# Interleaving of the last query-weight splits, the key turns and the mask step in the first phase of the LoRA plus cross-attention kernel

A Trainium2 kernel in raw Bass, reviewed for correctness before it was run.

## The reference

~~~python
import numpy as np
import jax
import jax.numpy as jnp
def _softmax(x, axis=-1):
    return jax.nn.softmax(x, axis=axis)
def _gelu(x):
    return jax.nn.gelu(x, approximate=True)
def _silu(x):
    return jax.nn.silu(x)
def _sigmoid(x):
    return jax.nn.sigmoid(x)
def _layernorm(x, axis=-1, eps=1e-05):
    m = jnp.mean(x, axis=axis, keepdims=True)
    v = jnp.var(x, axis=axis, keepdims=True)
    return (x - m) / jnp.sqrt(v + eps)
def _scatter_add(tgt, idx, src, axis=0):
    return tgt.at[idx].add(src)
def _segment_sum(src, seg, n):
    return jax.ops.segment_sum(src, seg, n)
kernel_name = 'mk_xattn_seq_d2_seqx_r4_de951d'
def setup_inputs(seed: int=0):
    np.random.seed(seed)
    _w = jnp.asarray
    def _rec_inputs():
        import jax
        import jax.numpy as jnp
        _rk = jax.random.key(seed)
        x = -0.000125 + 0.9999 * jax.random.normal(jax.random.fold_in(_rk, 1), (4, 512, 1024), jnp.float32)
        _lenS = 512 - jax.random.randint(jax.random.fold_in(_rk, 7), (4,), 0, max(1, 512 // 4) + 1, jnp.int32)
        _lenS2 = 64 - jax.random.randint(jax.random.fold_in(_rk, 8), (4,), 0, max(1, 64 // 4) + 1, jnp.int32)
        _ctx_4096P = jax.random.normal(jax.random.fold_in(_rk, 11), (4, 16, 1024), jnp.float32)
        _ctx_4096c = jax.random.dirichlet(jax.random.fold_in(_rk, 511), 0.3 * jnp.ones((16,), jnp.float32), (4, 64))
        _ctx_4096t = jnp.einsum('bsk,bkd->bsd', _ctx_4096c, _ctx_4096P)
        _ctx_4096t = _ctx_4096t * jax.lax.rsqrt(jnp.mean(jnp.square(_ctx_4096t)) + 1e-12) * 0.953939
        ctx_4096 = 3.56107e-06 + 0.0156241 * (_ctx_4096t + 0.3 * jax.random.normal(jax.random.fold_in(_rk, 611), (4, 64, 1024), jnp.float32))
        _validS = jnp.arange(512)[None, :] < _lenS[:, None]
        _validS2 = jnp.arange(64)[None, :] < _lenS2[:, None]
        _causal = jnp.tril(jnp.ones((512, 512), dtype=bool))
        mask_BxS2_ik0 = jnp.where(jnp.broadcast_to(_validS2[:, :], (4, 64)), 0, 1).astype(jnp.int32)
        return (x, ctx_4096, mask_BxS2_ik0)
    x, ctx_4096, mask_BxS2_ik0 = _rec_inputs()
    def _L0_xattn_setup():
        import jax, jax.numpy as jnp
        import numpy as np
        R = 64
        SCALING = 32.0 / R
        key = jax.random.key(seed)
        k1, k2, k3, k4 = jax.random.split(key, 4)
        B, S, H, NA, NB = (4, 512, 1024, 4, 8)
        x = jax.random.normal(k1, (B, S, H), dtype=jnp.float32)
        lora_A = jax.random.normal(k2, (NA, R, H), dtype=jnp.float32) * (1.0 / np.sqrt(H))
        lora_B = jax.random.normal(k3, (NB, H, R), dtype=jnp.float32) * (1.0 / np.sqrt(R))
        router_W = jax.random.normal(k4, (NB, H), dtype=jnp.float32) * (1.0 / np.sqrt(H))
        router_b = jnp.zeros((NB,), dtype=jnp.float32)
        return {'x': x, 'lora_A': lora_A, 'lora_B': lora_B, 'router_W': router_W, 'router_b': router_b}
    _L0_xattn_all = _L0_xattn_setup()
    _L0_xattn_in = {k: v for k, v in _L0_xattn_all.items() if k in ('lora_B', 'router_W', 'router_b')}
    del _L0_xattn_all
    def _L1_xattn_setup():
        import jax, jax.numpy as jnp
        import numpy as np
        H = 1024
        NH = 32
        HD = H // NH
        key = jax.random.key(seed)
        ks = jax.random.split(key, 12)
        B, L, V = (2, 256, 256)
        s = 1.0 / np.sqrt(H)
        return {'hidden_states': jax.random.normal(ks[0], (B, L, H), jnp.float32), 'vision_features': jax.random.normal(ks[1], (B, V, H), jnp.float32), 'attention_mask': jax.random.randint(ks[2], (B, V), 0, 2, jnp.int32), 'Wq': jax.random.normal(ks[3], (H, H), jnp.float32) * s, 'bq': jnp.zeros((H,), jnp.float32), 'Wk': jax.random.normal(ks[4], (H, H), jnp.float32) * s, 'bk': jnp.zeros((H,), jnp.float32), 'Wv': jax.random.normal(ks[5], (H, H), jnp.float32) * s, 'bv': jnp.zeros((H,), jnp.float32), 'Wo': jax.random.normal(ks[6], (H, H), jnp.float32) * s, 'bo': jnp.zeros((H,), jnp.float32), 'ln_g': jnp.ones((H,), jnp.float32), 'ln_b': jnp.zeros((H,), jnp.float32)}
    _L1_xattn_all = _L1_xattn_setup()
    _L1_xattn_in = {k: v for k, v in _L1_xattn_all.items() if k in ('Wq', 'bq', 'Wk', 'bk', 'Wv', 'bv', 'Wo', 'bo', 'ln_g', 'ln_b')}
    del _L1_xattn_all
    return {'x': x, 'ctx_4096': ctx_4096, 'mask_BxS2_ik0': mask_BxS2_ik0, 'L0_xattn_lora_B': _L0_xattn_in['lora_B'], 'L0_xattn_router_W': _L0_xattn_in['router_W'], 'L0_xattn_router_b': _L0_xattn_in['router_b'], 'L1_xattn_Wq': _L1_xattn_in['Wq'], 'L1_xattn_bq': _L1_xattn_in['bq'], 'L1_xattn_Wk': _L1_xattn_in['Wk'], 'L1_xattn_bk': _L1_xattn_in['bk'], 'L1_xattn_Wv': _L1_xattn_in['Wv'], 'L1_xattn_bv': _L1_xattn_in['bv'], 'L1_xattn_Wo': _L1_xattn_in['Wo'], 'L1_xattn_bo': _L1_xattn_in['bo'], 'L1_xattn_ln_g': _L1_xattn_in['ln_g'], 'L1_xattn_ln_b': _L1_xattn_in['ln_b']}
def reference(x, ctx_4096, mask_BxS2_ik0, L0_xattn_lora_B, L0_xattn_router_W, L0_xattn_router_b, L1_xattn_Wq, L1_xattn_bq, L1_xattn_Wk, L1_xattn_bk, L1_xattn_Wv, L1_xattn_bv, L1_xattn_Wo, L1_xattn_bo, L1_xattn_ln_g, L1_xattn_ln_b):
    import jax
    import jax.numpy as jnp
    def _L0_xattn_ref(x, lora_A, lora_B, router_W, router_b):
        import jax, jax.numpy as jnp
        import numpy as np
        R = 64
        SCALING = 32.0 / R
        logits = jnp.einsum('bsh,nh->bsn', x, router_W) + router_b
        w = jax.nn.softmax(logits, axis=-1)
        a_sum = jnp.einsum('bsh,arh->bsr', x, lora_A)
        y = jnp.einsum('bsr,nhr->bsnh', a_sum, lora_B)
        upd = jnp.einsum('bsn,bsnh->bsh', w, y)
        out = x + SCALING * upd
        return jnp.nan_to_num(out, nan=0.0, posinf=10000.0, neginf=-10000.0)
    def _L1_xattn_ref(hidden_states, vision_features, attention_mask, Wq, bq, Wk, bk, Wv, bv, Wo, bo, ln_g, ln_b):
        import jax, jax.numpy as jnp
        import numpy as np
        H = 1024
        NH = 32
        HD = H // NH
        B, L, _ = hidden_states.shape
        Vn = vision_features.shape[1]
        Q = (hidden_states @ Wq.T + bq).reshape(B, L, NH, HD)
        K = (vision_features @ Wk.T + bk).reshape(B, Vn, NH, HD)
        Vv = (vision_features @ Wv.T + bv).reshape(B, Vn, NH, HD)
        scores = jnp.einsum('blhd,bvhd->bhlv', Q, K) / np.sqrt(HD).astype(np.float32)
        mask = (attention_mask != 0)[:, None, None, :]
        scores = jnp.where(mask, scores, -jnp.inf)
        attn = jax.nn.softmax(scores, axis=-1)
        ctx = jnp.einsum('bhlv,bvhd->blhd', attn, Vv).reshape(B, L, H)
        attn_out = ctx @ Wo.T + bo
        x = hidden_states + attn_out
        mu = jnp.mean(x, axis=-1, keepdims=True)
        var = jnp.mean(jnp.square(x - mu), axis=-1, keepdims=True)
        return (x - mu) / jnp.sqrt(var + 1e-05) * ln_g + ln_b
    x = _L0_xattn_ref(x, ctx_4096, L0_xattn_lora_B, L0_xattn_router_W, L0_xattn_router_b)
    x = _L1_xattn_ref(x, ctx_4096, mask_BxS2_ik0, L1_xattn_Wq, L1_xattn_bq, L1_xattn_Wk, L1_xattn_bk, L1_xattn_Wv, L1_xattn_bv, L1_xattn_Wo, L1_xattn_bo, L1_xattn_ln_g, L1_xattn_ln_b)
    return x
_drawn_inputs = setup_inputs
def setup_inputs(seed=0):
    import zlib
    import numpy as np
    out = dict(_drawn_inputs(seed))
    spreads = {'L0_xattn_router_b': (0.0, 0.567),
     'L1_xattn_bq': (0.0, 0.8),
     'L1_xattn_bk': (0.0, 0.8),
     'L1_xattn_bv': (0.0, 0.1),
     'L1_xattn_bo': (0.0, 0.1),
     'L1_xattn_ln_g': (1.0, 0.2),
     'L1_xattn_ln_b': (0.0, 0.1)}
    factors = {'L1_xattn_Wq': 8.0, 'L1_xattn_Wk': 8.0, 'L1_xattn_Wv': 6.226}
    for name, (base, spread) in spreads.items():
        noise = np.random.default_rng([zlib.crc32(name.encode()), seed]).standard_normal(out[name].shape)
        drawn = base * np.exp(spread * noise) if base else spread * noise
        out[name] = jnp.asarray(drawn.astype(out[name].dtype))
    for name, factor in factors.items():
        out[name] = (out[name] * factor).astype(out[name].dtype)
    return out
~~~

## The kernel before

This version deadlocked:

~~~text
DeadlockException: Deadlock detected!
simulate(): machine quiescent with 14 timeline(s) still parked — deadlock:
  core 0 I-1489: parked on SemWait { wait: SyncWait { sync_type: semaphore, id: 122, ant_name: Some("kvlo_done"), wait_mode: sem_ge_imm, wait_value: Some(8), wait_reg: None }, receive_overhead_ns: 12 }
  core 0 I-266: parked on SemWait { wait: SyncWait { sync_type: semaphore, id: 122, ant_name: Some("kvlo_done"), wait_mode: sem_ge_imm, wait_value: Some(8), wait_reg: None }, receive_overhead_ns: 0 }
  core 0 I-5457: parked on SemWait { wait: SyncWait { sync_type: semaphore, id: 111, ant_name: Some("stage_hi"), wait_mode: sem_ge_imm, wait_value: Some(28), wait_reg: None }, receive_overhead_ns: 7 }
  core 0 I-5459: parked on DeviceAcquire { device: Engine { engine: DVE, component: WAIT_STAGE }, role: OTHER, parts: DeviceParts { mask: 65535, mode: 0 } }
  core 0 I-5461: parked on DeviceAcquire { device: Engine { engine: DVE, component: WAIT_STAGE }, role: OTHER, parts: DeviceParts { mask: 65535, mode: 0 } }
  core 0 I-5463: parked on DeviceAcquire { device: Engine { engine: DVE, component: WAIT_STAGE }, role: OTHER, parts: DeviceParts { mask: 65535, mode: 0 } }
  core 0 I-5465: parked on DeviceAcquire { device: Engine { engine: DVE, component: WAIT_STAGE }, role: OTHER, parts: DeviceParts { mask: 65535, mode: 0 } }
  core 0 I-5466: parked on DeviceAcquire { device: Engine { engine: DVE, component: WAIT_STAGE }, role: OTHER, parts: DeviceParts { mask: 65535, mode: 0 } }
[cut]
~~~

Parts that the change does not touch are left out, as marked.

~~~python
from contextlib import ExitStack
import concourse.bass as bass
from concourse import mybir
F32 = mybir.dt.float32
F32R = mybir.dt.float32r
I32 = mybir.dt.int32
U8 = mybir.dt.uint8
ALU = mybir.AluOpType
ACT = mybir.ActivationFunctionType
AX_X = mybir.AxisListType.X
P = 128
NB = 4
TOK = 512
TT = TOK // P
H = 1024
HALF = H // 2
KC = H // P
NH = 32
HD = H // NH
HPC = P // HD
V = 64
R = 64
NR = 8
RC = NR * R // P
LOG = R + NR
SCALE = float(HD) ** -0.5
LORA_SCALE = 32.0 / R
FAR = 3.0e38
EPS = 1e-5
WARM = 22
U = 256
TU = U // P
UNITS = NB * TOK // U
CHUNKS = UNITS * KC
TILES = NB * TOK // P
GROUPS = 2 * TILES
STEPS = CHUNKS + 22
ACT_HEADS = 4
EXPS = ACT_HEADS + 1
BASE = 6144
AT_W_HI = BASE
AT_W_LO = AT_W_HI + 32768
AT_ACT = AT_W_LO + 32768
AT_B = AT_ACT + 32768
AT_X = AT_B + 32768
AT_U = AT_X + 16384
AT_U_SB = AT_U + 16384
AT_SIGN = AT_U_SB + 4096
AT_FINITE = AT_SIGN + 8192
AT_H_T = AT_FINITE + 1024
AT_HN = AT_H_T + 6144
AT_QS = AT_HN + 4096
AT_STAGE = AT_QS + 8192
AT_A_RHS = AT_STAGE + 16384
AT_BO = AT_A_RHS + 2304
AT_WO_SB = AT_BO + 4096
Q_FIRST = (0, 1, 3, 4, 5, 6, 7, 2)
SEQ = ([("K", k) for k in range(7)] + [("B", k) for k in range(RC)] + [("K", 7)]
       + [("V", k) for k in range(KC)] + [("Q", k) for k in Q_FIRST])
PLACE = {what: n for n, what in enumerate(SEQ)}
def slot_of(what, k):
    return k if what == "Q" else 5 + (k if what == "K" else KC + k) % 3
def first_phase():
    def split(what, *ks):
        return [("split", PLACE[what, k]) for k in ks]
    def up(i, c, *between):
        return ([("rows", i, c - 2)] if c >= 2 else []) + [("update", i, c)] + list(between) + [("select", i, c)]
    out = [("context_in", 0)] + split("K", 0) + [("context_in", 1)] + split("K", 1) + [("keys", 0)] + split("K", 2)
    out += [("adapter",), ("keys", 1)] + split("K", 3) + [("keys", 2)] + split("K", 4) + [("keys", 3)] + split("K", 5, 6)
    out += split("B", 0, 1) + [("route", 0)] + split("B", 2, 3) + [("keys", 4)] + split("K", 7) + [("keys", 5)]
    out += [("expand", 0, 0)] + split("V", 0) + [("keys", 6), ("keys", 7), ("keys_out",), ("expand", 0, 1)] + split("V", 1, 2)
    for c in range(KC):
        out += [("values", c)]
        if c == KC - 1:
            out += [("values_out",)] + split("Q", 3) + up(0, c)
        else:
            out += up(0, c, *(split("V", c + 3) if c + 3 < KC else split("Q", c + 3 - KC)))
    for i in range(NB):
        for n, k in enumerate(Q_FIRST if i == 0 else range(KC)):
            out += [("query", i, 0, k)]
            if i == 0 and n + 3 < KC:
                out += split("Q", Q_FIRST[n + 3])
            if n < 2:
                out += [("rows", i, 6 + n), ("flush", i, 6 + n)]
                if i == NB - 1 and n == 1:
                    return out
            if i == 0 and 1 <= n < 5:
                out += [("turn", n - 1)]
            if i == 0 and n == 5:
                out += [("mask",)]
            if n == (5 if i == 0 else 2):
                out += [("route", i + 1)]
            if n >= 6:
                out += [("expand", i + 1, n - 6)]
            if i in (1, 2):
                out += [("output_weight", KC * (i - 1) + n)]
        out += [("query_out", i, 0)]
        for k in range(KC):
            out += [("query", i, 1, k)] + ([("query_out", i, 1)] if k == KC - 1 else []) + up(i + 1, k)
def second_phase():
    left = {s: [("query", NB - 1, 0, s + 2)] for s in range(6)}
    left[5] += [("query_out", NB - 1, 0)]
    for n in range(8):
        pair, k = n // 4, n % 4
        left[6 + n] = [("pair", pair, 2 * k), ("pair", pair, 2 * k + 1)] + ([("pair_out", pair)] if k == 3 else [])
    out = []
    for s in range(STEPS):
        out += left.get(s, []) + [("step", s)]
    return out
def run(stages):
    for what, *index in first_phase() + [("zero",)] + second_phase():
        if what in stages:
            stages[what](*index)
def live(n, total):
    return 0 <= n < total
def wait(eng, sem, value):
    if value > 0:
        eng.wait_ge(sem, value)
def output_group(s):
    p, c = s // KC, s % KC
    return (4 * (p - 1), c % 2) if c >= 6 else (4 * (p - 2) + 1 + c // 2, c % 2)
def xattn_kernel(nc, xT, ctxT, mask, BT, rWT, rb, WqT, bq, WkT, bk, WvT, bv, WoT, bo, ln_g, ln_b, out):
    x_v = xT.rearrange("b (k p) t -> b k p t", p=P)
    w_v = {n: w.rearrange("(k p) n -> k p n", p=P) for n, w in
           (("Q", WqT), ("K", WkT), ("V", WvT), ("O", WoT), ("B", BT))}
    ctx_v = ctxT.rearrange("(k p) v -> p k v", p=P)
    h_d = nc.dram_tensor("h_rows", (NB, TOK, H), F32, kind="Internal").ap()
    q_d = nc.dram_tensor("q_cols", (NB, KC, P, 2, TOK), F32, kind="Internal").ap()
    k_d = nc.dram_tensor("keys", (2, NB, P, KC, V), F32, kind="Internal").ap()
    v_d = nc.dram_tensor("values", (2, NB * V, H), F32, kind="Internal").ap()
    o_d = nc.dram_tensor("output_weights", (2, KC, P, H), F32, kind="Internal").ap()
    h_cols = h_d.rearrange("b (t p) (c n) -> b c p t n", p=P, n=P)
    h_tiles = h_d.rearrange("b (t p) n -> (b t) p n", p=P)
    v_heads = v_d.rearrange("l (b v) (c g s d) -> l b g s v c d", v=V, g=2, s=2, d=HD)
    out_v = out.rearrange("b (t p) n -> (b t) p n", p=P)
    with ExitStack() as ctx:
        def sb(name, shape, dt=F32):
            return ctx.enter_context(nc.sbuf_tensor(name, shape, dt))
        def at(name, shape, offset, dt=F32):
            return nc.alloc_sbuf_tensor_at(name, shape, dt, offset=offset)
        def sem(name):
            return ctx.enter_context(nc.semaphore(name))
        ident = sb("ident", [P, P])
        bq_c = sb("bq_c", [P, KC])
        bv_c = sb("bv_c", [P, KC])
        eps_c = sb("eps_c", [P, 1])
        mask_f = sb("mask_f", [P, NB, V])
        n_set = sb("n_set", [P, NB])
        n_inv = sb("n_inv", [P, NB])
        rb_b = sb("rb_b", [P, NR])
        a_sb = sb("a_sb", [P, TT, R])
        lg = sb("lg", [P, TT, NR])
        lg_max = sb("lg_max", [P, TT])
        lg_sum = sb("lg_sum", [P, TT])
        lg_inv = sb("lg_inv", [P, TT])
        w_sb = sb("w_sb", [P, TT, NR])
        s_min = [sb(f"s_min{k}", [P, TU * HPC]) for k in range(2)]
        s_sum = [sb(f"s_sum{k}", [P, TU * HPC]) for k in range(2)]
        s_inv = [sb(f"s_inv{k}", [P, TU * HPC]) for k in range(2)]
        stats = sb("stats", [P, 2, 6])
        mv = sb("mv", [P, 2])
        log_var = sb("log_var", [P, 1])
        guess = sb("guess", [P, 1])
        nudge = sb("nudge", [P, 1])
        rstd = sb("rstd", [P, 1])
        offset = sb("offset", [P, 1])
        assert nc.sbuf_base <= BASE
        w_hi = at("w_hi", [P, KC, H], AT_W_HI, F32R)
        w_lo = at("w_lo", [P, KC, H], AT_W_LO, F32R)
        act_hi = at("act_hi", [P, KC, TOK], AT_ACT, F32R)
        act_lo = at("act_lo", [P, KC, TOK], AT_ACT + 16384, F32R)
        b_hi = at("b_hi", [P, RC, H], AT_B, F32R)
        b_lo = at("b_lo", [P, RC, H], AT_B + 16384, F32R)
        x_sb = at("x_sb", [P, KC, TOK], AT_X)
        u_hi = at("u_hi", [P, RC, TOK], AT_U, F32R)
        u_lo = at("u_lo", [P, RC, TOK], AT_U + 8192, F32R)
        u_sb = [at(f"u_sb{k}", [P, NR, R], AT_U_SB + 2048 * k) for k in range(2)]
        pos = [at(f"pos{k}", [P, TOK], AT_SIGN + 2048 * k) for k in range(2)]
        neg = [at(f"neg{k}", [P, TOK], AT_SIGN + 4096 + 2048 * k) for k in range(2)]
        finite = [at(f"finite{k}", [P, TOK], AT_FINITE + 512 * k, U8) for k in range(2)]
        h_t = [at(f"h_t{k}", [P, TOK], AT_H_T + 2048 * k) for k in range(3)]
        hn_sb = [at(f"hn_sb{k}", [P, TT, P], AT_HN + 2048 * k) for k in range(2)]
        q_sb = [at(f"q_sb{k}", [P, 2, TOK], AT_QS + 4096 * k if k < 2 else AT_STAGE + 4096 * k, F32R) for k in range(4)]
        stage = [at(f"stage{k}", [P, H], AT_STAGE + 4096 * k) for k in range(4)]
        a_rhs = at("a_rhs", [P, KC, LOG], AT_A_RHS)
        bo_b = at("bo_b", [P, H], AT_BO)
        ctx_t = at("ctx_t", [P, KC, NB * V], AT_U)
        ctx_hi = at("ctx_hi", [P, KC, NB * V], AT_W_HI + 3 * 4096, F32R)
        ctx_lo = at("ctx_lo", [P, KC, NB * V], AT_W_LO + 3 * 4096, F32R)
        bk_b = at("bk_b", [P, H], AT_W_HI + 4096)
        kv_sb = [at(f"kv_sb{k}", [P, 2, HALF], (AT_W_HI, AT_W_LO)[k] + 2 * 4096, F32R) for k in range(2)]
        k_rows = at("k_rows", [P, 2, H], AT_QS)
        mask_i = at("mask_i", [P, NB * V], AT_HN, I32)
        wo_raw = [at(f"wo_raw{k}", [P, HALF], AT_STAGE + 2048 * k) for k in range(2)]
        wo_sb = [at(f"wo_sb{k}", [P, 2, HALF], (AT_STAGE + 4096, AT_WO_SB)[k], F32R) for k in range(2)]
        kbd = [at(f"kbd{n}", [P, KC, HPC * V], AT_B + 8192 * k, F32R) for k, n in enumerate(("_hi", "_lo"))]
        vbd = [at(f"vbd{n}", [P, KC, 2, P], AT_B + 16384 + 8192 * k, F32R) for k, n in enumerate(("_hi", "_lo"))]
        ctx_at = (AT_X, AT_ACT)
        cx_hi = [at(f"cx_hi{u}", [P, KC, U], ctx_at[u], F32R) for u in range(2)]
        cx_lo = [at(f"cx_lo{u}", [P, KC, U], ctx_at[u] + 8192, F32R) for u in range(2)]
        s_sb = [at(f"s_sb{k}", [P, TU * HPC, V], AT_U + 2048 * k) for k in range(4)]
        p_hi = [at(f"p_hi{k}", [P, 2, U], AT_U + 8192 + 2048 * k, F32R) for k in range(2)]
        p_lo = [at(f"p_lo{k}", [P, 2, U], AT_U + 12288 + 2048 * k, F32R) for k in range(2)]
        qb = [at(f"qb{k}", [P, 2, U], AT_U_SB + 2048 * k, F32R) for k in range(4)]
        wo_at = [(AT_STAGE, AT_STAGE + 4096), (AT_SIGN + 4096, AT_FINITE)] + [
            (AT_W_HI + 4096 * k, AT_W_LO + 4096 * k) for k in range(6)]
        wo_hi = [at(f"wo_hi{k}", [P, H], wo_at[k][0], F32R) for k in range(KC)]
        wo_lo = [at(f"wo_lo{k}", [P, H], wo_at[k][1], F32R) for k in range(KC)]
        z_sb = [at(f"z_sb{k}", [P, H], (AT_W_HI, AT_W_LO)[k // 2] + 4096 * (6 + k % 2)) for k in range(4)]
        g_b = at("g_b", [P, H], AT_QS)
        lb_b = at("lb_b", [P, H], AT_QS + 4096)
        ps = ctx.enter_context(nc.psum_tensor("ps", [P, 8, 512], F32))
        ps_q = [ps[:, k, :] for k in range(4)]
        ps_up = [ps[:, 4, :], ps[:, 5, :]]
        ps_hn = ps[:, 6, :]
        ps_u = [ps[:, 7, :], ps[:, 6, :]]
        ps_al = ps[:, 7, 0:TT * LOG].rearrange("p (t n) -> p t n", t=TT)
        ps_turn = ps[:, 7, :]
        ps_v = [ps[:, 0, 0:U], ps[:, 1, 0:U]]
        ps_o = [ps[:, 2, :], ps[:, 3, :]]
        ps_s = [ps[:, 4, :], ps[:, 5, :]]
        ps_t = [ps[:, 6, :].rearrange("p (g n) -> p g n", g=2), ps[:, 7, :].rearrange("p (g n) -> p g n", g=2)]
        ident_set, ident_ready, warm_set = sem("ident_set"), sem("ident_ready"), sem("warm_set")
        small_in, ctx_in, router_in, x_in = sem("small_in"), sem("ctx_in"), sem("router_in"), sem("x_in")
        stage_in = [sem(f"stage_in{k}") for k in range(4)]
        stage_hi, stage_lo = sem("stage_hi"), sem("stage_lo")
        ctxhi_done, ctxlo_done, a_step, mask_step = sem("ctxhi_done"), sem("ctxlo_done"), sem("a_step"), sem("mask_step")
        k_mm, v_mm, k_copied, turn_mm = sem("k_mm"), sem("v_mm"), sem("k_copied"), sem("turn_mm")
        kvhi_done, kvlo_done = sem("kvhi_done"), sem("kvlo_done")
        kv_stored = [sem(f"kv_stored{k}") for k in range(2)]
        al_mm, route, route_exp = sem("al_mm"), sem("route"), sem("route_exp")
        u_ready, ut_mm, uhi_done, ulo_done = sem("u_ready"), sem("ut_mm"), sem("uhi_done"), sem("ulo_done")
        up_mm, t_ready, f_ready = sem("up_mm"), sem("t_ready"), sem("f_ready")
        sign_step, sign_ready, h_ready = sem("sign_step"), sem("sign_ready"), sem("h_ready")
        hhi_done, hlo_done = sem("hhi_done"), sem("hlo_done")
        hn_mm, hn_copied = sem("hn_mm"), sem("hn_copied")
        hn_stored = [sem(f"hn_stored{k}") for k in range(2)]
        block_mm, q_mm, qhi_done, q_copied = sem("block_mm"), sem("q_mm"), sem("qhi_done"), sem("q_copied")
        q_stored = [sem(f"q_stored{k}") for k in range(4)]
        wo_raw_in = [sem(f"wo_raw_in{k}") for k in range(2)]
        wohi_done, wolo_done = sem("wohi_done"), sem("wolo_done")
        wo_stored = [sem(f"wo_stored{k}") for k in range(2)]
        slot_free = sem("slot_free")
        zeroed, gain_in = sem("zeroed"), sem("gain_in")
        k_in = [sem(f"k_in{k}") for k in range(2)]
        v_in = [sem(f"v_in{k}") for k in range(2)]
        q_in = [sem(f"q_in{k}") for k in range(4)]
        wo_in = [sem(f"wo_in{k}") for k in range(KC)]
        s_mm, s_scaled, min_done = sem("s_mm"), sem("s_scaled"), sem("min_done")
        exp_done, inv_done, p_ready = sem("exp_done"), sem("inv_done"), sem("p_ready")
        sub_done, sum_done = sem("sub_done"), sem("sum_done")
        pt_mm, phi_done, plo_done = sem("pt_mm"), sem("phi_done"), sem("plo_done")
        pv_mm, chi_done, clo_done = sem("pv_mm"), sem("chi_done"), sem("clo_done")
        o_mm, z_ready, bn_done, ag_done = sem("o_mm"), sem("z_ready"), sem("bn_done"), sem("ag_done")
        log_done, guess_done, nudge_done = sem("log_done"), sem("guess_done"), sem("nudge_done")
        rstd_done, offset_done, norm_done = sem("rstd_done"), sem("offset_done"), sem("norm_done")
        gain_done, out_ready, last_half = sem("gain_done"), sem("out_ready"), sem("last_half")
        res_in = [sem(f"res_in{k}") for k in range(4)]
        out_stored = [sem(f"out_stored{k}") for k in range(4)]
        ALL = NB * KC
        def split_part(both, n):
            what, k = SEQ[n]
            return both["B"][:, k, :] if what == "B" else both["W"][:, slot_of(what, k), :]
        def tile_at(s, c_tile, shift):
            return 2 * (s // KC - shift) + c_tile
        block = ctx.enter_context(nc.Block())
        @block.sync
        def _(sp):
            def load_weight(n):
                what, k = SEQ[n]
                wait(sp, stage_lo, n - 3)
                sp.dma_start(stage[n % 4][:], w_v[what][k]).then_inc(stage_in[n % 4], 16)
            def load_x(i, c):
                sp.dma_start(x_sb[:, c, :], x_v[i, c]).then_inc(x_in, 16)
            sp.dma_start(ctx_t[:], ctx_v).then_inc(ctx_in, 16)
            for n in range(3):
                load_weight(n)
            sp.dma_start(a_rhs[:, :, R:LOG], rWT.rearrange("(k p) n -> p k n", p=P)).then_inc(router_in, 16)
            sp.dma_start(rb_b[:], rb.unsqueeze(0).to_broadcast([P, NR])).then_inc(router_in, 16)
            load_weight(3)
            for c in range(KC):
                load_x(0, c)
            def small(i):
                if i == 0:
                    for dst, src in ((bq_c, bq), (bv_c, bv)):
                        sp.dma_start(dst[:], src).then_inc(small_in, 16)
                    sp.dma_start(mask_i[:], mask.rearrange("b v -> (b v)").unsqueeze(0).to_broadcast([P, NB * V])).then_inc(small_in, 16)
                    sp.dma_start(bk_b[:], bk.unsqueeze(0).to_broadcast([P, H])).then_inc(small_in, 16)
                    sp.dma_start(bo_b[:], bo.unsqueeze(0).to_broadcast([P, H])).then_inc(small_in, 16)
            def split(n):
                if n + 4 < len(SEQ):
                    load_weight(n + 4)
            def turn(r):
                t, half = r // 2, r % 2
                sp.wait_ge(kvlo_done, 4 + r + 1)
# ... lines 296 to 381 left out
            def store_out(n):
                if n == TILES - 1:
                    sp.wait_ge(out_ready, 2 * TILES - 1)
                    sp.wait_ge(last_half, 2)
                else:
                    sp.wait_ge(out_ready, 2 * n + 2)
                sp.dma_start(out_v[n], z_sb[n % 4][:]).then_inc(out_stored[n % 4], 16)
            def step(s):
                c = s % KC
                if live(s + 1, CHUNKS) and s >= 1:
                    load_q(s + 1)
                if s in (1, 2):
# ... lines 394 to 425 left out
                for at_c, load, n in ((6, True, tile_at(s, 0, 1)), (0, True, tile_at(s, 1, 2)),
                                      (1, False, tile_at(s, 0, 3)), (5, False, tile_at(s, 1, 3))):
                    if c == at_c and live(n, TILES):
                        (load_res if load else store_out)(n)
            run({"split": split, "turn": turn, "values_out": values_out, "route": small, "update": update, "select": select,
                 "flush": flush, "query_out": query_out, "pair_out": pair_out, "output_weight": output_weight, "zero": zero, "step": step})
            for k in range(4):
                sp.wait_ge(out_stored[k], 16 * TILES // 4)
        @block.tensor
        def _(pe):
            def three(dst, pairs, first=True, last=True):
                n = len(pairs)
                for j, (lh, ll, rh, rl) in enumerate(pairs):
                    pe.matmul(dst, lh, rh, start=(first and j == 0), stop=False)
                    pe.matmul(dst, lh, rl, start=False, stop=False)
                    mm = pe.matmul(dst, ll, rh, start=False, stop=(last and j == n - 1))
                return mm
            pe.wait_ge(warm_set, 1)
            for n in range(WARM):
                pe.matmul(ps_up[0], act_hi[:, 0, 0:P], act_hi[:, 0, :], start=True, stop=True)
            def project(what, k):
                s = slot_of(what, k)
                pe.wait_ge(stage_lo, PLACE[what, k] + 1)
                for g in range(4):
                    t, cols = g // 2, slice(g % 2 * HALF, (g % 2 + 1) * HALF)
                    if what == "V" and k == 0:
                        pe.wait_ge(k_copied, g + 1)
                    rows = slice(t * P, (t + 1) * P)
# ... lines 454 to 460 left out
            def values(k):
                project("V", k).then_inc(v_mm, 1)
            def turn(r):
                t, half = r // 2, r % 2
                if r == 0:
# ... lines 466 to 514 left out
            def query(i, g, k):
                if i == 0 and g == 0:
                    pe.wait_ge(stage_lo, PLACE["Q", k] + 1)
                    first, last = k == 0, k == 2
                else:
                    first, last = k == 0, k == KC - 1
                if g == 0:
                    pe.wait_ge(hlo_done, KC * i + k + 1)
                for j in range(4):
                    if first:
                        if i == 0 and g == 0:
                            pe.wait_ge(kvlo_done, j + 1)
                        else:
                            pe.wait_ge(q_copied, KC * i + 4 * g + j - 3)
                    cols = slice((4 * g + j) * P, (4 * g + j + 1) * P)
# ... lines 530 to 535 left out
            def pair(n, k):
                for j in range(2):
                    c = 4 + 2 * n + j
                    if k == 0:
                        pe.wait_ge(q_copied, ALL - 4 if n == 0 else ALL - 4 + j + 1)
                    cols = slice(c * P, (c + 1) * P)
                    mm = three(ps_q[2 + j], [(w_hi[:, k, cols], w_lo[:, k, cols], act_hi[:, k, :], act_lo[:, k, :])],
                               first=(k == 0), last=(k == KC - 1))
                    if k == KC - 1:
                        mm.then_inc(q_mm, 1)
                if n == 1 and k < KC - 1:
                    mm.then_inc(slot_free, 1)
            def scores(n):
# ... lines 549 to 596 left out
            def step(s):
# ... lines 598 to 604 left out
                if live(s - 6, CHUNKS):
                    context(s - 6)
            run({"keys": keys, "values": values, "turn": turn, "route": a_and_logits, "expand": expand, "update": update,
                 "rows": h_rows, "query": query, "pair": pair, "step": step})
        @block.vector
        def _(dve):
# ... lines 611 to 615 left out
            def adapter():
                for n in range(3):
                    if n >= 1:
                        dve.wait_ge(a_step, n)
                    dve.tensor_tensor(a_rhs[:, :, 0:R], ctx_t[:, :, 0:R] if n == 0 else a_rhs[:, :, 0:R],
                                      ctx_t[:, :, (n + 1) * R:(n + 2) * R], ALU.add).then_inc(a_step, 1)
            def split(n):
                dve.wait_ge(stage_hi, n + 1)
                dve.tensor_tensor(split_part({"B": b_lo, "W": w_lo}, n), stage[n % 4][:],
                                  split_part({"B": b_hi, "W": w_hi}, n), ALU.subtract).then_inc(stage_lo, 1)
            def keys_out():
                dve.wait_ge(small_in, 80)
                dve.wait_ge(k_mm, KC)
                for g in range(4):
                    cols = slice(g % 2 * HALF, (g % 2 + 1) * HALF)
                    dve.tensor_tensor(k_rows[:, g // 2, cols], ps_q[g], bk_b[:, cols], ALU.add).then_inc(k_copied, 1)
            def turn(r):
                dve.wait_ge(kvhi_done, 4 + r + 1)
                dve.tensor_tensor(kv_sb[r % 2][:, 1, :], ps_turn, kv_sb[r % 2][:, 0, :], ALU.subtract).then_inc(kvlo_done, 1)
# ... lines 635 to 775 left out
            def step(s):
# ... lines 777 to 785 left out
                o = 4 * (s // KC - 2) + c // 2
                if c % 2 == 0 and live(o, GROUPS):
                    residual(o)
                for at_c, stage_, n in ((2, moments, tile_at(s, 0, 2)), (3, newton, tile_at(s, 0, 2)),
                                        (6, moments, tile_at(s, 1, 2)), (7, newton, tile_at(s, 1, 2))):
                    if c == at_c and live(n, TILES):
                        stage_(n)
            run({"context_in": context_in, "adapter": adapter, "split": split, "keys_out": keys_out, "turn": turn,
                 "values_out": values_out, "mask": mask_addend, "route": router, "expand": expand, "update": update,
                 "select": select, "flush": flush, "query_out": query_out, "pair_out": pair_out, "output_weight": output_weight,
# ... lines 796 to 803 left out
        def _(act):
            act.preload_act_table_set("natural_log_exp_and_others")
            def context_in(half):
                ks = slice(4 * half, 4 * half + 4)
                act.wait_ge(ctx_in, 16)
                act.activation(ctx_hi[:, ks, :], ctx_t[:, ks, :], ACT.Copy).then_inc(ctxhi_done, 1)
            def split(n):
                what, k = SEQ[n]
                act.wait_ge(stage_in[n % 4], 16 * (n // 4 + 1))
                if what == "K":
                    wait(act, k_mm, k - 2)
                if what == "V" and k < 3:
                    act.wait_ge(k_mm, KC + k - 2)
                if what == "V" and k >= 3:
                    act.wait_ge(v_mm, k - 2)
                if what == "Q" and k == 1:
                    act.wait_ge(k_copied, 4)
                if what == "Q" and k == 2:
                    for j in range(2):
                        act.wait_ge(kv_stored[j], 192)
                if what == "Q" and k >= 3:
                    act.wait_ge(v_mm, KC)
                act.activation(split_part({"B": b_hi, "W": w_hi}, n), stage[n % 4][:], ACT.Copy).then_inc(stage_hi, 1)
            def turn(r):
                act.wait_ge(turn_mm, r + 1)
                act.wait_ge(kv_stored[r % 2], 64 + 64 * (r // 2))
# ... lines 830 to 844 left out
            def select(i, c):
                m = KC * i + c
                act.wait_ge(h_ready, m + 1)
                if i >= 1 and c < KC - 1:
                    act.wait_ge(block_mm, 14 * (i - 1) + 7 + c + 1)
                if i >= 1 and c == KC - 1:
                    act.wait_ge(q_mm, KC * i)
                act.activation(act_hi[:, c, :], h_t[m % 3][:], ACT.Copy).then_inc(hhi_done, 1)
# ... lines 853 to 857 left out
            def query_out(i, g):
                if i == 0 and g == 0:
                    act.wait_ge(small_in, 80)
                for j in range(4):
# ... lines 862 to 901 left out
            def step(s):
# ... lines 903 to 909 left out
                for at_c, stage_, n in ((2, inverse_deviation, tile_at(s, 0, 2)), (4, normalise, tile_at(s, 0, 2)),
                                        (6, inverse_deviation, tile_at(s, 1, 2)), (0, normalise, tile_at(s, 1, 3))):
                    if c == at_c and live(n, TILES):
                        stage_(n)
            run({"context_in": context_in, "split": split, "turn": turn, "values_out": values_out, "route": router_exp,
                 "expand": expand, "select": select, "query_out": query_out, "pair_out": pair_out,
                 "output_weight": output_weight, "step": step})
        @block.gpsimd
        def _(pool):
# ... lines 919 to 951 left out
            def gain(n, half):
                cols = slice(half * HALF, (half + 1) * HALF)
                if n == 0 and half == 0:
                    pool.wait_ge(gain_in, 32)
                pool.wait_ge(norm_done, n + 1)
# ... lines 957 to 961 left out
            def step(s):
# ... lines 963 to 967 left out
                for at_c, stage_, n, half in (
# ... lines 969 to 971 left out
                        (3, shift, tile_at(s, 1, 3), 0), (4, shift, tile_at(s, 1, 3), 1)):
                    if c == at_c and live(n, TILES) and (n, half) != (TILES - 1, 1):
                        stage_(n, half)
            run({"expand": expand, "update": update, "zero": zero, "step": step})
def kernel(x, ctx_4096, mask_BxS2_ik0, L0_xattn_lora_B, L0_xattn_router_W, L0_xattn_router_b, L1_xattn_Wq, L1_xattn_bq,
# ... lines 977 to 980 left out
    def lay(a, *axes):
        a = np.asarray(a)
        return np.ascontiguousarray(a.transpose(axes) if axes else a)
    def columns(a):
        return lay(np.asarray(a).reshape(KC, P), 1, 0)
# ... lines 986 to 998 left out
    args = [nc.dram_tensor(n, a.shape, mybir.dt.from_np(a.dtype), kind="ExternalInput").ap() for n, a in arrays.items()]
    out = nc.dram_tensor("out", (NB, TOK, H), F32, kind="ExternalOutput").ap()
# ... lines 1001 to 1004 left out
~~~

## The change

The first phase emits one global list of stages, and each engine runs its share of that list in order. The change moves the four key turns one query block earlier, to blocks 0 to 3 of the first batch. It puts the mask step at block 4 and holds the split of query weight chunk 2 until block 5. That chunk lands in the weight slot that also serves as the staging buffer `kv_sb`, so its split should follow every turn and its stores while still preceding the last query block, which consumes it.

~~~diff
--- before.py
+++ after.py
@@ -77,17 +77,17 @@
             out += up(0, c, *(split("V", c + 3) if c + 3 < KC else split("Q", c + 3 - KC)))
     for i in range(NB):
         for n, k in enumerate(Q_FIRST if i == 0 else range(KC)):
             out += [("query", i, 0, k)]
-            if i == 0 and n + 3 < KC:
-                out += split("Q", Q_FIRST[n + 3])
+            if i == 0 and (n < 4 or n == 5):
+                out += split("Q", Q_FIRST[n + 3 if n < 4 else KC - 1])
             if n < 2:
                 out += [("rows", i, 6 + n), ("flush", i, 6 + n)]
                 if i == NB - 1 and n == 1:
                     return out
-            if i == 0 and 1 <= n < 5:
-                out += [("turn", n - 1)]
-            if i == 0 and n == 5:
+            if i == 0 and n < 4:
+                out += [("turn", n)]
+            if i == 0 and n == 4:
                 out += [("mask",)]
             if n == (5 if i == 0 else 2):
                 out += [("route", i + 1)]
             if n >= 6:
~~~

## The check

The check is the build for the chip, then a run in the instruction-level simulator with its race detector on. The run must end, and the outputs must be finite and agree with the reference within bounds. The ways it can end:

A. it passes
B. a data race: two accesses to the same memory (SBUF, PSUM or DRAM) that nothing orders, a PSUM bank conflict among them
C. a semaphore race: a wait that different increments can meet, or an increment or clear that is not ordered with a wait and can change what the wait sees
D. deadlock or hang: instructions wait on each other for ever, whether the build finds the cycle, the simulator stops, or the run times out
E. NaN or inf turns up in an output or on the way
F. wrong values: finite, but they differ from the reference by more than the check allows
G. a read of memory that was never written or still holds another tile's data, or an access out of bounds
H. the build refuses the kernel: no space, an operand or instruction that the hardware rules do not allow, or a check of the builder such as low-precision accumulation
I. the chip stops the program with an error

## The review, before the run

All engines walk the same stage list. A wait is therefore safe if whatever satisfies it stands earlier in the list, or is an acyclic part of the same stage.

**The old cycle.** At n=4 the list held `split Q2` and then `turn(3)`. ACT's Q2 split waits `act.wait_ge(kv_stored[j], 192)` for both buffers. `kv_stored[1]` reaches 192 only through SP's stores of turn 3. Those need `kvlo_done` 8, hence ACT's own `turn(3)`, queued behind the split. This matches the dump: waits on `kvlo_done` 8, and DVE on `stage_hi` 28.

**The new order, i=0, g=0.**
- n=0: query 0, split Q4, rows/flush 6, turn 0.
- n=1: query 1, split Q5, rows/flush 7, turn 1.
- n=2: query 3, split Q6, turn 2.
- n=3: query 4, split Q7, turn 3.
- n=4: query 5, mask.
- n=5: query 6, split Q2, route 1.
- n=6: query 7, expand. n=7: query 2, expand.

**Split order.** `SEQ` places Q0, Q1, Q3, Q4, Q5, Q6, Q7, Q2 at 20 to 27. The `up` loop emits 20 to 22. `Q_FIRST[n + 3 if n < 4 else KC - 1]` then gives 4, 5, 6, 7 and finally 2. None is lost or repeated, so `stage_hi` and `stage_lo` still reach 28 in order.

**PE waits.** Query 4 at n=3 needs `stage_lo` 24, produced at n=0. Queries 5, 6 and 7 need 25, 26 and 27, from n=1, 2 and 3. Query 2 at n=7 needs 28, from n=5. All are earlier.

**SP loads.** `load_weight(27)` is issued at split 23 and waits `stage_lo` 24, which ACT and DVE supply in that same stage. Later splits load nothing.

**`kv_stored`.** `64 + 64 * (r // 2)` implies 64 per buffer from the values and 64 per turn. Turn 0 waits buffer 0 at 64, from `values_out`; turn 2 waits it at 128, from turn 0. Buffer 1 behaves likewise. After turns 2 and 3 both stand at 192, two blocks before the Q2 split.

**Weight slot 2 reuse.** ACT overwrites `w_hi` slot 2 only after all stores have completed. DVE overwrites `w_lo` slot 2 after `stage_hi` 28, so it inherits that order. Slots 3 and 4 (`ctx_hi`/`ctx_lo`) are guarded by `v_mm` 8, and slot 1 (`bk_b`) by `k_copied` 4.

**Turn 0 one block earlier.** `ps_turn` is bank 7, while `ps_hn` is bank 6, so rows and flush 7 after turn 0 share no bank with it. The other first-phase users of bank 7, `ps_al` and `ps_u[0]` of batch 0, come far earlier, and batch 1's come at n=5 and later. `k_rows` is written in `keys_out`. It shares `AT_QS` with `q_sb[0]` and `q_sb[1]`, first written by `query_out(0, 0)` after every turn. The body of PE's `turn` is cut. A wait there on rows or flush 7 would close a new cycle, and the banks give no reason for one.

**Stage buffers.** Q2 uses `stage[3]`, which aliases `q_sb[3]`. The latter is written after the query whose PE part waited for `stage_lo` 28.

**Accumulation.** For i=0, g=0 the group starts at k=0 and ends at k=2, matching `Q_FIRST`. The changed placement does not alter it.

**Least trust.** `mask_i` sits at `AT_HN`, under `hn_sb[0]`, and the mask stage follows the row copies both before and after the change. It is safe only if hidden code converts `mask_i` to `mask_f` before `hn_sb[0]` is first written. DVE stalled ahead of the mask stage in the deadlocked run, so that run is no evidence. The second phase had not run there either. The edit adds no hazard to these places, and the SBUF layout already built.

Chances: A 72, B 7, C 2, D 8, E 1, F 7, G 1, H 1, I 1.

Forecast: A.

## The result

The version read memory that it had not written, or went out of bounds.

~~~text
RuntimeError: Attempt to read data for sbuf tensor mask_i_88 (id: 72) accessed memory that's potentially conflicting with
  - hn_sb0_69 (line 140, 
~~~

## The repair

A later version passed the same check. Against the failing version:

~~~diff
--- before.py
+++ after.py
@@ -184,19 +184,19 @@
         stage = [at(f"stage{k}", [P, H], AT_STAGE + 4096 * k) for k in range(4)]
         a_rhs = at("a_rhs", [P, KC, LOG], AT_A_RHS)
         bo_b = at("bo_b", [P, H], AT_BO)
         ctx_t = at("ctx_t", [P, KC, NB * V], AT_U)
         ctx_hi = at("ctx_hi", [P, KC, NB * V], AT_W_HI + 3 * 4096, F32R)
         ctx_lo = at("ctx_lo", [P, KC, NB * V], AT_W_LO + 3 * 4096, F32R)
         bk_b = at("bk_b", [P, H], AT_W_HI + 4096)
         kv_sb = [at(f"kv_sb{k}", [P, 2, HALF], (AT_W_HI, AT_W_LO)[k] + 2 * 4096, F32R) for k in range(2)]
         k_rows = at("k_rows", [P, 2, H], AT_QS)
-        mask_i = at("mask_i", [P, NB * V], AT_HN, I32)
+        mask_i = at("mask_i", [P, NB * V], AT_WO_SB, I32)
         wo_raw = [at(f"wo_raw{k}", [P, HALF], AT_STAGE + 2048 * k) for k in range(2)]
         wo_sb = [at(f"wo_sb{k}", [P, 2, HALF], (AT_STAGE + 4096, AT_WO_SB)[k], F32R) for k in range(2)]
         kbd = [at(f"kbd{n}", [P, KC, HPC * V], AT_B + 8192 * k, F32R) for k, n in enumerate(("_hi", "_lo"))]
         vbd = [at(f"vbd{n}", [P, KC, 2, P], AT_B + 16384 + 8192 * k, F32R) for k, n in enumerate(("_hi", "_lo"))]
         ctx_at = (AT_X, AT_ACT)
         cx_hi = [at(f"cx_hi{u}", [P, KC, U], ctx_at[u], F32R) for u in range(2)]
         cx_lo = [at(f"cx_lo{u}", [P, KC, U], ctx_at[u] + 8192, F32R) for u in range(2)]
         s_sb = [at(f"s_sb{k}", [P, TU * HPC, V], AT_U + 2048 * k) for k in range(4)]
         p_hi = [at(f"p_hi{k}", [P, 2, U], AT_U + 8192 + 2048 * k, F32R) for k in range(2)]
~~~

## Why

**The overlap.** `mask_i = at("mask_i", [P, NB * V], AT_HN, I32)` takes 4 * 64 * 4 = 1024 bytes per partition from `AT_HN`. `hn_sb` is placed by `AT_HN + 2048 * k`, so `hn_sb[0]` takes the 2048 bytes from the same address. All of `mask_i` lies under the first half of `hn_sb[0]`. The plan works only if the mask is consumed before the first write of `hn_sb[0]`.

**The order.**
1. SP loads `mask_i` in `small(0)`, on the `("route", 0)` stage. The five DMAs there add 80 to `small_in`, and DVE waits for 80 in `keys_out`. The load has therefore landed before DVE reaches any later stage.
2. The stage list then emits the eight `up(0, c)` groups. From c = 2 on, each begins with `("rows", i, c - 2)`, so rows 0 to 5 of batch 0 are turned there. Rows 6 and 7 follow at query positions n = 0 and n = 1, each with a `flush`.
3. `("mask",)` comes only at n = 4. DVE is the only engine that binds it, as `"mask": mask_addend`.

By then batch 0's row blocks have been through the two `hn_sb` buffers. `mask_addend` reads bytes last written as `hn_sb[0]`, and the simulator reports a read of `mask_i_88` conflicting with `hn_sb0_69`.

The copy bodies are left out. DVE as the copier of rows 6 and 7 is an inference: DVE and SP bind `flush`, ACT does not, and DMA cannot read PSUM.

**The edit did not create this.** It moved the mask from n = 5 to n = 4, and rows and flushes 6 and 7 come earlier in either case. The old version stopped before reaching the mask: DVE was parked on `stage_hi` 28. That is the Q2 split, which the old list emitted at n = 4. Curing the deadlock exposed the older fault.

**The repair.** Its one line puts `mask_i` at `AT_WO_SB`. Among the printed allocations, only `wo_sb[1]` uses those bytes. It belongs to the `output_weight` stages, which are emitted for i = 1 and 2, after the mask stage of batch 0. The mask now lasts from its load until its read, so this cures the fault rather than silencing the check. The space was already allocated: `AT_WO_SB` works out to 224512, and `wo_sb[1]` ends at 228608, below 229376.

The changed split and turn lines have no part in the overlap, and the changed mask line leaves the mask behind the row copies, as before. Since the passing version differs only in the `mask_i` line, its pass also shows that the new order removes the deadlock.

**Not settled.** The message is cut and names no instruction, so it does not say which row block wrote last. The semaphore chain that keeps later writes of `wo_sb[1]` behind the mask read lies in omitted lines; the passing run is the evidence for it. Emitting the mask before the first copy into `hn_sb[0]` might also work; not run.

## On a chip

It would do harm: the code's addresses and order have the mask read take the bits of adapter-output rows as int32, so the attention mask would be wrong with nothing in the printed code to stop it. This rests on the code alone; no chip run is shown, and the conversion to `mask_f` is left out, so the form of the wrong result is open.

## The review in hindsight

The review found the right place and argued itself out of it. Under "Least trust" it wrote that the mask stage "follows the row copies both before and after the change", and then: "It is safe only if hidden code converts `mask_i` to `mask_f` before `hn_sb[0]` is first written." It gave G 1 and forecast A.

The unchecked assumption was that some other stage might do the conversion. The printed code pointed the other way. DVE binds `"mask": mask_addend`, the list emits `("mask",)` once, and `keys_out`, where DVE waits for the mask load, is printed whole and converts nothing. The stage order then gives the overwrite: `up` emits rows from c = 2, and rows and flushes 6 and 7 precede n = 4.

The second slip was to let "The edit adds no hazard to these places" settle the matter. That sentence is true, but the question was whether the version passes. The review itself had noted that DVE stalled ahead of the mask stage, so the earlier run had never tested that read.

Its account of the deadlock, the split order and the `kv_stored` counts was right; the deadlock dump and the later pass agree with it.

## What to carry to other kernels

When a change removes a deadlock, review every stage behind the old stopping point as new code, because the earlier run may have tested none of it. For each pair of buffers placed by hand over the same bytes, write down the last read of the first and the first write of the second in stage order, and the wait or explicit drain that orders them. If safety depends on an unseen early read, look for the stage that is bound to do that read. A hazard older than the edit can still fail the check.
